# A change to a kernel

A Trainium2 kernel in raw Bass. Each change is traced through the code before it is run; then its result is given, and at the end why.

## The inputs

The reference program's inputs, by name, type and shape:

~~~text
x: float32 [4, 512, 256]
ctx_1024: float32 [4, 64, 256]
L0_attn_w_q: float32 [256, 256]
L0_attn_w_k: float32 [256, 256]
L0_attn_w_v: float32 [256, 256]
L0_attn_w_o: float32 [256, 256]
L0_xattn_wq: float32 [256, 256]
L0_xattn_bq: float32 [256]
L0_xattn_wk: float32 [256, 256]
L0_xattn_bk: float32 [256]
L0_xattn_wv: float32 [256, 256]
L0_xattn_bv: float32 [256]
L0_xattn_wo: float32 [256, 256]
L0_xattn_bo: float32 [256]
L0_ffn_router_w: float32 [8, 256]
L0_ffn_w1: float32 [8, 1024, 256]
L0_ffn_w2: float32 [8, 256, 1024]
~~~

## The kernel

This version passes the check below. Parts that the changes do not touch are left out, as marked.

~~~python
from contextlib import ExitStack
import concourse.bass as bass
from concourse import mybir
F32 = mybir.dt.float32
BF16 = mybir.dt.bfloat16
F32R = mybir.dt.float32r
I32 = mybir.dt.int32
U32 = mybir.dt.uint32
ALU = mybir.AluOpType
ACT = mybir.ActivationFunctionType
AX = mybir.AxisListType
P = 128
NB, S, D = 4, 512, 256
H, HD = 16, 16
SC = 64
T = NB * S
# ... lines 17 to 19 left out
NE, FF = 8, 1024
KF = FF // P
HG = 4
NU = H // HG
VW = 32
# ... lines 25 to 34 left out
NSLOT = (2 * T) // P + NE - 1
PAD_BLOCK = NE * CAP
EARLY = 2 * (NB - 1) * S // P - NE + 1
assert EARLY * P <= 2 * (NB - 1) * S - NE * (P - 1) + P - 1
META_GROUPS = ((0, 1), (1, 4), (4, 8), (8, 12), (12, EARLY), (EARLY, 20), (20, 24), (24, 28), (28, 32), (32, 36), (36, NSLOT))
assert all(hi == lo for (_, hi), (lo, _) in zip(META_GROUPS, META_GROUPS[1:]))
# ... lines 41 to 66 left out
MAXW = 3 * H
# ... lines 68 to 73 left out
def decoder_layer(nc, x, xT, ctxT, wqT, wkT, wvT, woT, xwq, xbq, xwk, xbk, xwv, xbv, xwo, xbo,
                  rwT, w1T, w2T, out):
    ctx = ExitStack()
    KB = 1024
    BASE = 16512
    R_CONST = BASE
    R_Q = R_CONST + 11 * KB + 768
    R_K = R_Q + 64 * KB
    R_V = R_K + 64 * KB
    R_O = R_V + 16 * KB
    R_P = R_O + 32 * KB
    R_END = R_P + 20 * KB
    assert R_END <= nc.sbuf_usable_end, (R_END, nc.sbuf_usable_end)
    place = {}
    def sb(name, cols, dt, region, rows=P):
        width = cols * (2 if dt == BF16 else 4)
        at = place.get(region, region)
        place[region] = at + (width + 31) // 32 * 32
        return nc.alloc_sbuf_tensor_at(name, [rows, cols], dt, offset=at)
    def sem(name):
        return ctx.enter_context(nc.semaphore(name))
    def ds(start, n):
        return slice(start, start + n) if isinstance(start, int) else bass.ds(start, n)
# ... lines 97 to 108 left out
    numbers = sb("numbers", NSLOT, F32, R_CONST, 1)
# ... lines 110 to 120 left out
    more = sb("more", NE, F32, R_CONST)
    base = sb("base", NE, BF16, R_CONST)
    pos = sb("pos", QT * NE, F32, R_CONST)
    prod = sb("prod", 2 * QT * NE, F32, R_CONST)
    slot = [sb(f"slot{i}", 2 * QT, U32, R_CONST) for i in range(2)]
    cnt = sb("cnt", NE, F32, R_CONST, 1)
    ntile = sb("ntile", NE, F32, R_CONST, 1)
    done_early = sb("done_early", NE + 1, F32, R_CONST, 1)
    room = sb("room", NE, F32, R_CONST, 1)
    spare = sb("spare", NE, F32, R_CONST, 1)
    ends = sb("ends", NE, F32, R_CONST, 1)
    wide = sb("wide", NSLOT * NE, F32, R_CONST, 1)
    wide2 = sb("wide2", NSLOT * NE, F32, R_CONST, 1)
    planf = [sb(f"planf{i}", NSLOT, F32, R_CONST, 1) for i in range(3)]
    plan = [sb(f"plan{i}", NSLOT, I32, R_CONST, 1) for i in range(2)]
    nmx = [sb(f"nmx{i}", HG * QT, F32, R_CONST) for i in range(2)]
    mres = [sb(f"mres{i}", HG * QT, F32, R_CONST) for i in range(2)]
    m3 = [sb(f"m3_{i}", M3W, BF16, R_CONST) for i in range(2)]
    mT = [sb(f"mT{i}", P, BF16, R_CONST, 3 * HG * QT) for i in range(2)]
    assert place[R_CONST] <= R_Q
    qst = sb("qst", NB * H * S, BF16, R_Q, MROWS)
    kst = sb("kst", KBUF * HB * S, BF16, R_K, MROWS)
    vall = sb("vall", NT * D, F32, R_V)
    W_REG = R_K + 32 * KB
    place[W_REG] = W_REG
    parts = [[sb(f"parts{i}{n}", 3 * S, BF16, W_REG) for n in "qk"] for i in range(2)]
    tmp = [[sb(f"tmp{i}{n}", S, F32, W_REG) for n in "qk"] for i in range(2)]
    wq_s = sb("wq_s", KD * D, F32, W_REG)
    wk_s = sb("wk_s", KD * D, F32, W_REG)
    wv_s = sb("wv_s", KD * D, F32, W_REG)
    wq_p = sb("wq_p", KD * D, F32, W_REG)
    wk_p = sb("wk_p", KD * D, F32, W_REG)
    assert place[W_REG] <= R_K + 64 * KB
    place[R_Q] = R_Q + 48 * KB
    xTb = [sb(f"xTb{b}", KD * S, F32, R_Q) for b in range(NB)]
    assert place[R_Q] <= R_K
    oT = sb("oT", NB * NU * S, F32, R_O)
    probs = [sb(f"probs{i}", S, F32, R_P) for i in range(8)]
    vu = [sb(f"vu{i}", QT * HG * VW, F32, R_P) for i in range(2)]
    wn = D * KD
    place[R_V] = R_V
    xr = sb("xr", NT * D, F32, R_V)
    LATE = R_K + 32 * KB
    place[LATE] = LATE
    wo_s = sb("wo_s", wn, F32, LATE)
    xwq_s = sb("xwq_s", wn, F32, LATE)
    xwo_s = sb("xwo_s", wn, F32, LATE)
    bo_s = sb("bo_s", D, F32, LATE)
    rw_s = sb("rw_s", KD * NE, F32, LATE)
    bq_s = sb("bq_s", KD, F32, LATE)
    bk_s = sb("bk_s", KD, F32, LATE)
    bq4_s = sb("bq4_s", KD, F32, LATE)
    kept = place[LATE]
    xwk_s = sb("xwk_s", wn, F32, LATE)
    xwv_s = sb("xwv_s", wn, F32, LATE)
    ctx_s = sb("ctx_s", wn, F32, LATE)
    bv_s = sb("bv_s", D, F32, LATE)
    assert place[LATE] <= R_K + 48 * KB
    place[LATE] = kept
    ybuf2 = [sb(f"ybuf2_{i}", D, F32, LATE) for i in range(QT)]
    xTs2 = sb("xTs2", KD * S, F32, LATE)
# ... lines 182 to 187 stand in the diff
        place[R_Q + 8 * KB * e] = R_Q + 8 * KB * e
    k2h = [sb(f"k2h{m}", KW, F32R, R_K) for m in range(KD)]
    k2l = [sb("k2l0", KW, F32R, R_K), at_expert(5, "k2l1", KW, F32R)]
    v2bd = at_expert(2, "v2bd", NB * NP * 2 * VW, F32)
    v2all = at_expert(3, "v2all", NB * D, F32)
    q2t = at_expert(3, "q2t", KD * S, F32)
    qh = sb("qh", KD * S, F32R, R_K)
    ql = sb("ql", KD * S, F32R, R_K)
    assert place[R_K] <= LATE
# ... lines 197 to 202 stand in the diff
    mres2 = sb("mres2", H * QT, F32, R_P)
    m32 = sb("m32", QT * MAXW, BF16, R_P)
    mT2 = sb("mT2", S, BF16, R_P, MAXW)
    assert place[R_P] <= R_END
    Y_REG = R_K + 48 * KB
    osb = [sb(f"osb{i}", D, F32, Y_REG) for i in range(2)]
    o2 = [sb(f"o2_{i}", D, F32, Y_REG) for i in range(2)]
    ybuf = [[sb(f"ybuf{i}", D, F32, Y_REG) for i in range(QT)], ybuf2]
    xTs = [sb("xTs", KD * S, F32, Y_REG), xTs2]
    pick = sb("pick", NP * P, BF16, Y_REG, MAXW)
    mine = sb("mine", HB, F32, Y_REG)
    rec = [sb(f"rec{i}", H, F32, Y_REG) for i in range(2)]
    bst = [[sb(f"bst{ph}_{i}", 6, F32, Y_REG) for i in range(QT)] for ph in range(2)]
    mv = [sb(f"mv{ph}", 2 * QT, F32, Y_REG) for ph in range(2)]
    ve = [sb(f"ve{ph}", QT, F32, Y_REG) for ph in range(2)]
    nm = [sb(f"nm{ph}", QT, F32, Y_REG) for ph in range(2)]
# ... lines 219 to 225 stand in the diff
    w1c = [sb(f"w1c{i}", KD * FF, F32, R_O) for i in range(2)]
    hidT = [sb(f"hidT{i}", FF, F32, R_O) for i in range(2)]
    xt = [sb(f"xt{i}", D, F32, R_O) for i in range(2)]
    xtT = [sb(f"xtT{i}", D, F32, R_O) for i in range(2)]
    yw = [sb(f"yw{i}", D, F32, R_O) for i in range(2)]
    mt = sb("mt", 2 * NSLOT, F32, R_O)
    fst = [sb(f"fst{i}", 6, F32, R_O) for i in range(NT)]
    fmv = sb("fmv", 2 * NT, F32, R_O)
    fve = sb("fve", NT, F32, R_O)
    fnm = sb("fnm", NT, F32, R_O)
    frs = sb("frs", NT, F32, R_O)
    fmr = sb("fmr", NT, F32, R_O)
    assert place[R_O] <= R_P
    ps = ctx.enter_context(nc.psum_tensor("ps", [P, 8, 512], F32))
    scr = [nc.dram_tensor(f"scr{n}", [NHB, 3, P, S], BF16).ap() for n in "qk"]
    x2d = nc.dram_tensor("x2d", [T, D], F32).ap()
    acc = nc.dram_tensor("acc", [T, D], F32).ap()
    metas = nc.dram_tensor("metas", [(PAD_BLOCK + 1) * P, 2], F32).ap()
    s_w = [sem(f"w{n}_loaded") for n in "qkv"]
    s_pad = sem("pad_ready")
    s_padded = sem("metas_padded")
    s_late = sem("late_weights_loaded")
    s_xr = [sem(f"residual_loaded_{b}") for b in range(NB)]
    s_c = sem("ctx_proj_ready")
    s_k2t = sem("k2_ready")
    s_k2p = sem("k2_parts_ready")
    s_k2h = sem("k2_high_blocks_ready")
    s_k2l = sem("k2_low_blocks_ready")
    s_v2 = sem("v2_ready")
    s_v2set = sem("v2_blocks_set")
    s_v2bd = sem("v2_blocks_ready")
    s_bq4 = sem("bq_scaled")
    s_fill = sem("constants_step")
    s_tp1 = sem("o_turned")
    s_rec = sem("sum_inverse")
    s_on = sem("o_normed")
    s_tp2 = sem("o_back")
    s_o2 = sem("o_copied")
    s_op = sem("out_proj")
    s_y = sem("residual_sum")
    s_bn = sem("stats")
    s_mv = sem("mean_var")
    s_ve = sem("var_eps_and_mean")
    s_pow = sem("rstd")
    s_rstd = sem("rstd_and_shift")
    s_xn = sem("x_normed")
    s_tp3 = sem("x_turned")
    s_xTs = sem("x_turned_copied")
    s_q2 = sem("q2_proj_ready")
    s_q2t = sem("q2_ready")
    s_qh = sem("q2_high_ready")
    s_ql = sem("q2_low_ready")
    s_m2r = sem("max2_scores_ready")
    s_m2f = sem("max2_scores_used")
    s_m2s = sem("max2_split_step")
    s_m2p = sem("max2_parts_ready")
    s_m2t = sem("max2_turned")
    s_m2c = sem("max2_copied")
    s_e2 = sem("scores2_ready")
    s_exp2 = sem("probs2_ready")
    s_pv2 = sem("pv2_done")
    s_oev2 = sem("o2_ready")
    s_xb = sem("bias_added")
    s_x2 = [sem("x2_stored"), sem("acc_stored")]
    s_x2l = [sem("x2_last_stored"), sem("acc_last_stored")]
    s_lg = sem("logits_ready")
    s_rx = sem("router_exp_ready")
    s_rt = sem("routing_step")
    s_pos = sem("positions_ready")
    s_slot = sem("slots_ready")
    s_disp = [sem(f"metas_scattered_{i}") for i in range(2)]
    s_cnt = sem("count_matmul_ready")
    s_plan = sem("plan_step")
    s_planned = sem("plan_ready")
    s_we = sem("expert_weights_loaded")
    s_mt = [sem(f"meta_loaded_{n}") for n in range(len(META_GROUPS))]
    s_g = [sem(f"x_gathered_{n}") for n in range(2)]
    s_tpx = sem("tile_x_turned")
# ... lines 304 to 309 stand in the diff
    s_sc = sem("outputs_added")
    s_fin = [sem(f"sums_loaded_{b}") for b in range(NB)]
    s_fs = sem("final_stats")
    s_fa = sem("final_mean_var")
    s_fm = sem("final_shift_ready")
    s_fv = sem("final_var_eps")
    s_xt0 = sem("gather_buffers_cleared")
    s_fr = sem("final_rstd_ready")
    s_fn = sem("final_normed")
    s_fl = sem("final_normed_last")
    s_out = sem("output_stored")
    s_xT = [sem(f"xT_loaded_{b}") for b in range(NB)]
    s_ident = sem("ident_ready")
    s_const = sem("const_ready")
    s_p1 = sem("part1_ready")
    s_p2 = sem("part2_ready")
    s_p3 = [sem(f"part3_ready_{n}") for n in range(2)]
    s_st = [[sem(f"{n}_parts_stored_{i}") for n in "qk"] for i in range(2)]
    s_stack = [sem(f"stacks_loaded_{n}") for n in range(2)]
    s_ones = sem("ones_rows_loaded")
    s_turn = sem("weight_columns_sorted")
    s_mready = sem("ring_ready")
    s_mfree = sem("ring_used")
    s_msplit = sem("max_split_step")
    s_m3 = sem("max_parts_ready")
    s_mrow = [sem("max_rows_even_loaded"), sem("max_rows_odd_loaded")]
    s_e = sem("scores_ready")
    s_exp = sem("probs_ready")
    s_pv = sem("pv_done")
    s_oev = sem("o_ready")
    s_vu = sem("v_unit_ready")
    def bank(n, k=1):
        return ps[:, n:n + k, :].rearrange("p a b -> p (a b)")
    FILLED = 21
    LG_STEP, SEL_STEP, POS_STEP, RT = 2, 17, 18, 21
    def slot_meta(t, c):
        return mt[:, 2 * t + c:2 * t + c + 1]
    block = ctx.enter_context(nc.Block())
    def ready(*use):
        return RING[use] + 1
    def ring_bank(*use):
        return RING[use] % 4
    def q_cols(w, h):
        return (w * HG + h) * S
    def k_cols(w, h):
        return (w * HG + h) % (KBUF * HB) * S
    def tiles_of(ph, b):
        return QT * E_AT[ph, b]
    def rows_of(ph, b):
        return QT * X_AT[ph, b]
    def router_bank(b):
        return 1 if b < NB - 1 else 7
    def ring2(i):
        return 6 - i % 2
    def third_part(engine, hb, qk):
        part = parts[hb % 2][qk]
        engine.tensor_tensor(part[:, 2 * S:3 * S], tmp[hb % 2][qk][:, :], part[:, S:2 * S],
                             ALU.subtract).then_inc(s_p3[hb % 2], 1)
    @block.sync
    def _(sp):
        def load_x(b):
            sp.dma_start(xTb[b][:, :].rearrange("p (k n) -> p k n", k=KD),
# ... lines 372 to 451 left out
        def load_expert(e):
            sp.dma_start(wexp[:, ds(e * EW, KF * D)].rearrange("p (k n) -> p k n", k=KF),
                         w2T[ds(e, 1)].rearrange("e (k p) n -> p (e k) n", p=P)).then_inc(s_we, 16)
# ... lines 455 to 472 left out
        def load_w1(t, j):
            e = sp.value_load(plan[0][0:1, ds(t, 1)], min_val=0, max_val=NE - 1)
            if not (isinstance(t, int) and t < 2):
                sp.wait_ge(s_mm1, t - 1)
            sp.dma_start(w1c[j % 2][:, :].rearrange("p (k f) -> p k f", k=KD),
                         w1T[ds(e, 1)].rearrange("e (k p) f -> p (e k) f", p=P)).then_inc(s_w1c[j % 2], 16)
        sp.wait_ge(s_on, NE_TILES)
        sp.wait_ge(s_planned, 1)
        sp.wait_ge(s_disp[0], 16 * 2 * QT * 2)
        sp.wait_ge(s_disp[1], 16 * 2 * QT)
        def load_meta(t, group):
            row = sp.value_load(plan[1][0:1, ds(t, 1)], min_val=0, max_val=PAD_BLOCK * P)
            sp.dma_start(mt[:, 2 * t:2 * t + 2], metas[ds(row, P), :]).then_inc(s_mt[group], 16)
# ... lines 486 to 494 left out
        for t in range(2, NSLOT):
            load_w1(t, t)
            for group, (lo, hi) in enumerate(META_GROUPS):
                if lo == EARLY and t == EARLY - 5:
                    sp.wait_ge(s_planned, 2)
# ... lines 500 to 502 left out
        sp.wait_ge(s_sc, 16 * NSLOT)
# ... lines 504 to 512 left out
    def _(pool):
# ... lines 514 to 528 left out
        def copy(to, of, start=0):
            v = one[start:start + of.shape[0], :]
            for _ in of.shape[2:]:
                v = v.unsqueeze(1)
            return pool.tensor_tensor(to, of, v.to_broadcast(list(of.shape)), ALU.mult)
# ... lines 534 to 553 left out
        def max_parts(w):
# ... lines 555 to 560 left out
            pool.tensor_tensor(rs[:, :], mx[:, :], out3[:, 0, :], ALU.subtract).then_inc(s_msplit, 1)
# ... lines 562 to 564 left out
            pool.tensor_tensor(out3[:, 2, :], rs[:, :], out3[:, 1, :], ALU.subtract).then_inc(s_m3, 1)
# ... lines 566 to 591 left out
        for m, step, n, start in ((first_row, T, NE, 0), (steps, P, CAP, 0), (numbers, 1, NSLOT, 0), (falling, -1, NE, NE), (steps1, P, CAP, P)):
# ... lines 593 to 607 left out
        assert filled[0] == FILLED
# ... lines 609 to 663 left out
        def known(t):
            return (NB - 1) * S if t < EARLY else T
# ... lines 666 to 692 left out
        for t in range(NSLOT):
            if t + 3 == EARLY:
                for k in range(2):
                    pool.wait_ge(s_x2l[k], 16)
            if t + 3 < NSLOT:
# ... lines 698 to 708 left out
    def _(act):
        def part1(hb, qk):
# ... lines 711 to 713 left out
            act.activation(parts[hb % 2][qk][:, 0:S], ps[:, ring_bank("qk"[qk], hb), :], ACT.Copy,
                           scale=SCALE if qk == 0 else 1.0).then_inc(s_p1, 1)
        def part2(hb, qk):
            act.wait_ge(s_mfree, ready("qk"[qk], hb))
            act.activation(parts[hb % 2][qk][:, S:2 * S], tmp[hb % 2][qk][:, :], ACT.Copy).then_inc(s_p2, 1)
        def copy_o2(ph, b, t):
            n = tiles_of(ph, b) + t
            act.wait_ge(s_tp2, n + 1)
            act.activation(o2[n % 2][:, :], ps[:, 2, 0:D], ACT.Copy).then_inc(s_o2, 1)
# ... lines 723 to 746 left out
        def copy_xT(ph, b, pair):
# ... lines 748 to 752 left out
            act.activation(xTs[ph][:, :].rearrange("p (k t) -> p k t", k=KD)[:, :, 2 * P * pair:2 * P * (pair + 1)],
                           ps[:, 4, :].rearrange("p (k t) -> p k t", k=KD), ACT.Copy).then_inc(s_xTs, 1)
# ... lines 755 to 765 left out
        def q2_high(b):
            act.wait_ge(s_q2t, KD * (b + 1))
            act.activation(qh[:, :], q2t[:, :], ACT.Copy).then_inc(s_qh, 1)
# ... lines 769 to 773 left out
        def o2_out(b, g):
            act.wait_ge(s_pv2, NU * b + g + 1)
            act.activation(oT[:, (NU * b + g) * S:(NU * b + g + 1) * S], ps[:, 7, :], ACT.Copy).then_inc(s_oev2, 1)
# ... lines 777 to 808 left out
            if e2 is not None:
                copy_o2(1, e2, 1)
            if x is not None:
                exp2(x, 2)
                exp2(x, 3)
                o2_out(x, 0)
            if e2 is not None:
                copy_o2(1, e2, 2)
            if x is not None:
                exp2(x, 4)
                exp2(x, 5)
                o2_out(x, 1)
            if e2 is not None:
                copy_o2(1, e2, 3)
            if x is not None:
                exp2(x, 6)
                exp2(x, 7)
                o2_out(x, 2)
            q2_high(n)
            if x is not None:
                o2_out(x, 3)
            if e2 is not None:
                normalise(1, e2)
        for n in range(NB):
            stage(n)
        def last_cross():
            copy_xT(1, 1, 0)
            copy_xT(1, 1, 1)
            copy_o2(1, 2, 0)
            copy_o2(1, 2, 1)
            copy_o2(1, 2, 2)
            router_exp(1)
            copy_o2(1, 2, 3)
            exp2(3, 0)
            exp2(3, 1)
            normalise(1, 2)
            exp2(3, 2)
            exp2(3, 3)
            copy_xT(1, 2, 0)
            copy_xT(1, 2, 1)
            o2_out(3, 0)
            exp2(3, 4)
            exp2(3, 5)
            o2_out(3, 1)
            exp2(3, 6)
            exp2(3, 7)
            o2_out(3, 2)
            router_exp(2)
            o2_out(3, 3)
        last_cross()
        for t in range(QT):
            copy_o2(1, 3, t)
        normalise(1, 3)
        def copy_xtT(t, j):
            act.wait_ge(s_tpx, t + 1)
            act.activation(xtT[j % 2][:, :], ps[:, 6, 0:D], ACT.Copy).then_inc(s_xtT, 1)
        copy_xtT(0, 0)
        copy_xT(1, 3, 0)
        copy_xT(1, 3, 1)
        copy_xtT(1, 1)
        router_exp(3)
        act.activation(ahead[:, 2:3], ahead[:, 1:2], ACT.Gelu)
# ... lines 871 to 888 stand in the diff
                           scale=frs[:, n:n + 1]).then_inc(s_fn, 1)
    @block.vector
    def _(dve):
        def rest_of_part1(hb, qk):
            dve.wait_ge(s_p1, 2 * hb + qk + 1)
            if hb >= 2:
                dve.wait_ge(s_p3[hb % 2], hb // 2 * 2)
            dve.scalar_tensor_tensor(
                out=tmp[hb % 2][qk][:, :], in0=ps[:, ring_bank("qk"[qk], hb), :],
                scalar=SCALE if qk == 0 else 1.0, in1=parts[hb % 2][qk][:, 0:S],
                op0=ALU.mult, op1=ALU.subtract).then_inc(s_mfree, 1)
        def v_out(b, i):
            dve.wait_ge(s_mready, ready("v", b, i))
            dve.tensor_copy(vall[:, (b * QT + 2 * i) * D:(b * QT + 2 * i + 2) * D],
                            ps[:, ring_bank("v", b, i), :]).then_inc(s_mfree, 1)
        def row_max(w, k):
            if k == 0 and w >= 2:
                dve.wait_ge(s_m3, w + 1)
            dve.wait_ge(s_mready, ready("max", w, k))
            dve.tensor_reduce(nmx[w % 2][:, k:k + 1], ps[:, ring_bank("max", w, k), :], AX.X, ALU.max,
                              negate=True).then_inc(s_mfree, 1)
        def max_T(w):
            dve.wait_ge(s_mready, ready("turn", w))
            if w >= 2:
                dve.wait_ge(s_mrow[w % 2], 48 * (w // 2) + 16 * (w % 2))
            dve.tensor_copy(mT[w % 2][:, :],
                            ps[:, ring_bank("turn", w), :].bitcast(BF16)[0:3 * HG * QT, 0:P]).then_inc(s_mfree, 1)
        def unit_maxima(w):
            for k in range(MT):
                row_max(w, k)
                if k == QK_AT and w - 2 in Q_IN:
                    rest_of_part1(Q_IN[w - 2], 0)
                if k == QK_AT and w - 2 in K_IN:
                    rest_of_part1(K_IN[w - 2], 1)
                if k == V_AT and w - 2 in V_IN:
                    v_out(*V_IN[w - 2])
                if w > 0 and k == (FIRST_TURN_AT if w == 1 else TURN_AT):
                    max_T(w - 1)
        for qk, (w_s, w_p) in enumerate(((wq_s, wq_p), (wk_s, wk_p))):
            dve.wait_ge(s_w[qk], 16)
            dve.tensor_copy(w_p[:, :].rearrange("p (a d h) -> p a d h", d=HD, h=HB),
                            w_s[:, :].rearrange("p (a h d) -> p a d h", d=HD, h=HB)).then_inc(s_turn, 1)
        for qk in range(2):
            rest_of_part1(0, qk)
        for qk in range(2):
            dve.wait_ge(s_p2, qk + 1)
            third_part(dve, 0, qk)
        for qk in range(2):
            rest_of_part1(1, qk)
        for i in range(2):
            v_out(0, i)
        for qk in range(2):
            rest_of_part1(2, qk)
        for i in range(2):
            v_out(1, i)
        for qk in range(2):
            rest_of_part1(3, qk)
        for w in range(2):
            unit_maxima(w)
        def context_v():
            dve.wait_ge(s_c, 1)
            dve.wait_ge(s_late, 16 * 11)
            dve.tensor_tensor(v2all[:, :].rearrange("p (b n) -> p b n", b=NB), bank(0, 2).rearrange("p (b n) -> p b n", b=NB),
                              bv_s[:, :].unsqueeze(1).to_broadcast([P, NB, D]), ALU.add).then_inc(s_v2, 1)
            dve.tensor_scalar(bq4_s[:, :], bq_s[:, :], SCALE, None, ALU.mult).then_inc(s_bq4, 1)
        def context_k():
# ... lines 955 to 961 left out
            dve.tensor_tensor(k2tl[:, :], k2t[:, :], k2th[:, :], ALU.subtract).then_inc(s_k2p, 1)
# ... lines 963 to 1017 left out
        def q2_low(b):
            dve.wait_ge(s_qh, b + 1)
            dve.tensor_tensor(ql[:, :], q2t[:, :], qh[:, :], ALU.subtract).then_inc(s_ql, 1)
# ... lines 1021 to 1025 left out
        def max2_parts(b):
# ... lines 1027 to 1031 left out
            dve.tensor_tensor(mres2[:, :], nmx2[:, :], out3[:, :, 0], ALU.subtract).then_inc(s_m2s, 1)
# ... lines 1033 to 1035 left out
            dve.tensor_tensor(out3[:, :, 2], mres2[:, :], out3[:, :, 1], ALU.subtract).then_inc(s_m2p, 1)
# ... lines 1037 to 1053 left out
        def router_logits(b):
            assert done[0] == RT * b
# ... lines 1056 to 1059 left out
            assert done[0] == RT * b + LG_STEP
# ... lines 1061 to 1072 left out
        def second_choice(b):
# ... lines 1074 to 1076 left out
            assert done[0] == RT * b + SEL_STEP
        def slots(b):
            dve.wait_ge(s_pos, b + 1)
            step(dve.tensor_tensor(v3(pos), ps[:, router_bank(b), 64:64 + QT * NE].rearrange("p (t e) -> p t e", e=NE),
                                   over_tiles(first_row[:, :]), ALU.add))
            assert done[0] == RT * b + POS_STEP
            step(dve.tensor_tensor(prod[:, :].rearrange("p (k a) -> p k a", k=2), top[:, :].rearrange("p (k a) -> p k a", k=2),
                                   pos[:, :].unsqueeze(1).to_broadcast([P, 2, QT * NE]), ALU.mult))
            if b >= 2:
                dve.wait_ge(s_disp[b % 2], 16 * 2 * QT * (b // 2))
            with nc.allow_low_precision(reason="row numbers are whole"):
                dve.tensor_reduce(slot[b % 2][:, :], prod[:, :].rearrange("p (a e) -> p a e", e=NE), AX.X, ALU.add).then_inc(s_slot, 1)
            step(dve.tensor_reduce(more[:, :], sel[:, :].rearrange("p (t e) -> p e t", e=NE), AX.X, ALU.add))
            step(dve.tensor_tensor(base[:, :], base[:, :], more[:, :], ALU.add))
            assert done[0] == RT * (b + 1)
# ... lines 1092 to 1103 left out
        def slot_plan(lo, hi, skipped):
# ... lines 1105 to 1112 left out
            plan_step(dve.tensor_copy(plan[0][:, lo:hi], planf[0][:, 0:n]))
# ... lines 1114 to 1118 left out
            dve.tensor_copy(plan[1][:, lo:hi], planf[2][:, 0:n]).then_inc(s_planned, 1)
        def plan_early():
# ... lines 1121 to 1127 left out
            slot_plan(0, EARLY, 0.0)
            plan_step(dve.tensor_tensor(room[:, :], ntile[:, :], ends[:, :], ALU.subtract))
            plan_step(dve.tensor_scalar(room[:, :], room[:, :], float(EARLY), 0.0, ALU.add, ALU.max))
            plan_step(dve.tensor_tensor(done_early[:, 0:NE], room[:, :], ntile[:, :], ALU.min))
        def plan_rest():
# ... lines 1133 to 1137 left out
            plan_step(dve.tensor_tensor(room[:, :], ntile[:, :], done_early[:, 0:NE], ALU.subtract))
# ... lines 1139 to 1141 left out
            slot_plan(EARLY, NSLOT, done_early[:, 0:1])
        def stage(n):
# ... lines 1144 to 1177 left out
                max2_T(x)
            if r is not None:
                choose(r, 0)
            if e2 is not None:
                norm_o(1, e2, 1)
            if r is not None:
                second_choice(r)
            if e2 is not None:
                norm_o(1, e2, 2)
                add_residual(1, e2, 0)
            if r is not None:
                slots(r)
            if e2 is not None:
                norm_o(1, e2, 3)
                add_residual(1, e2, 1)
                add_residual(1, e2, 2)
                add_residual(1, e2, 3)
            q2_low(n)
        for n in range(NB):
            stage(n)
        def last_cross():
            norm_o(1, 2, 0)
            row_max2(3, 0)
            row_max2(3, 1)
            norm_o(1, 2, 1)
            row_max2(3, 2)
            row_max2(3, 3)
            router_logits(1)
            norm_o(1, 2, 2)
            add_residual(1, 2, 0)
            row_max2(3, 4)
            row_max2(3, 5)
            probabilities(1)
            norm_o(1, 2, 3)
            add_residual(1, 2, 1)
            row_max2(3, 6)
            row_max2(3, 7)
            max2_parts(3)
            choose(1, 0)
            add_residual(1, 2, 2)
            add_residual(1, 2, 3)
            max2_T(3)
            second_choice(1)
            slots(1)
            router_logits(2)
            probabilities(2)
            choose(2, 0)
            second_choice(2)
        def last_end():
            norm_o(1, 3, 0)
            slots(2)
            norm_o(1, 3, 1)
            plan_early()
            norm_o(1, 3, 2)
            add_residual(1, 3, 0)
            norm_o(1, 3, 3)
            for t in range(1, QT):
                add_residual(1, 3, t)
        last_cross()
        last_end()
        router_logits(3)
# ... lines 1239 to 1256 stand in the diff
            dve.wait_ge(s_fin[b], 16)
            for n in tiles:
                dve.bn_stats(fst[n][:, :], xr[:, n * D:(n + 1) * D]).then_inc(s_fs, 1)
            dve.wait_ge(s_fs, QT * (b + 1))
            for n in tiles:
                dve.bn_aggr(fmv[:, 2 * n:2 * n + 2], fst[n][:, :]).then_inc(s_fa, 1)
            dve.wait_ge(s_fa, QT * (b + 1))
            mean, var = (fmv[:, :].rearrange("p (t c) -> p t c", c=2)[:, sl, c] for c in range(2))
            dve.tensor_scalar(fve[:, sl], var, EPS, None, ALU.add).then_inc(s_fv, 1)
            dve.tensor_scalar(fnm[:, sl], mean, -1.0, None, ALU.mult).then_inc(s_fv, 1)
        dve.wait_ge(s_fm, NB)
        for n in range(NT - QT, NT):
            dve.tensor_scalar(xr[:, n * D:(n + 1) * D], xr[:, n * D:(n + 1) * D], frs[:, n:n + 1], fmr[:, n:n + 1],
                              ALU.mult, ALU.add).then_inc(s_fl, 1)
    @block.tensor
    def _(pe):
        def ring_free(*use):
            n = RING[use]
            if n >= 4:
                pe.wait_ge(s_mfree, n - 3)
        def max_half(w, k):
            h, qt = k // QT, k % QT
            ring_free("max", w, k)
            pe.matmul(ps[:, ring_bank("max", w, k), :], qst[0:ROWS, q_cols(w, h) + qt * P:q_cols(w, h) + (qt + 1) * P],
                      kst[0:ROWS, k_cols(w, h):k_cols(w, h) + S], start=True, stop=True).then_inc(s_mready, 1)
        def max_turn(w):
            pe.wait_ge(s_m3, w + 3)
            ring_free("turn", w)
            pe.transpose(ps[:, ring_bank("turn", w), :].bitcast(BF16)[0:M3W, 0:P], m3[w % 2][:, :],
                         identb[:, :]).then_inc(s_mready, 1)
        def project(hb, qk):
            b, m = hb // 2, hb % 2
            if m == 0 and qk == 0:
                pe.wait_ge(s_xT[b], 16)
            if hb == 0:
                pe.wait_ge(s_turn, qk + 1)
            ring_free("qk"[qk], hb)
            for k in range(KD):
                mm = pe.matmul(ps[:, ring_bank("qk"[qk], hb), :],
                               (wq_p, wk_p)[qk][:, k * D + m * P:k * D + (m + 1) * P],
                               xTb[b][:, k * S:(k + 1) * S], start=(k == 0), stop=(k == KD - 1))
            mm.then_inc(s_mready, 1)
        def project_v(b, i):
            if (b, i) == (0, 0):
                pe.wait_ge(s_w[2], 16)
            ring_free("v", b, i)
            for half in range(2):
                for k in range(KD):
                    t = k * S + (2 * i + half) * P
                    mm = pe.matmul(ps[:, ring_bank("v", b, i), half * D:(half + 1) * D], xTb[b][:, t:t + P],
                                   wv_s[:, k * D:(k + 1) * D], start=(k == 0), stop=(k == KD - 1))
            mm.then_inc(s_mready, 1)
        for hb in range(4):
            if hb >= 2:
                for i in range(2):
                    project_v(hb - 2, i)
            for qk in range(2):
                project(hb, qk)
        pe.wait_ge(s_ident, 3)
        def next_half(w, k):
            if k == 0 and w % 2 == 0:
# ... lines 1318 to 1337 left out
        def pv(u, kt):
# ... lines 1339 to 1342 left out
            for h in range(HG):
                mm = pe.matmul(ps[VW * h:VW * (h + 1), 7, :],
                               vu[u % 2][:, (kt * HG + h) * VW:(kt * HG + h + 1) * VW],
                               probs[(kt % 2) * HG + h][:, :], start=(kt == 0), stop=(kt == QT - 1))
            mm.then_inc(s_pv, 1)
        def turn_o(ph, b, t):
# ... lines 1349 to 1352 left out
            for g in range(NU):
                at = (b * NU + g) * S + t * P
                mm = pe.transpose(ps[:, 0, g * P:(g + 1) * P], oT[:, at:at + P], identf[:, :])
            mm.then_inc(s_tp1, 1)
        def turn_back(ph, b, t):
# ... lines 1358 to 1360 left out
            for k in range(KD):
                mm = pe.transpose(ps[:, 2, k * P:(k + 1) * P], osb[n % 2][:, k * P:(k + 1) * P], identf[:, :])
            mm.then_inc(s_tp2, 1)
        def out_proj(ph, b, t):
# ... lines 1365 to 1368 left out
            for k in range(KD):
                mm = pe.matmul(ps[:, 3, 0:D], o2[n % 2][:, k * P:(k + 1) * P],
                               (wo_s, xwo_s)[ph][:, k * D:(k + 1) * D], start=(k == 0), stop=(k == KD - 1))
            mm.then_inc(s_op, 1)
# ... lines 1373 to 1408 left out
        def context_v():
            pe.wait_ge(s_late, 16 * 11)
            pe.wait_ge(s_mfree, ready("turn", NUN - 1))
            for i in range(2):
                for b in range(NB):
                    for k in range(KD):
                        mm = pe.matmul(ps[i * SC:(i + 1) * SC, b // 2, (b % 2) * D:(b % 2 + 1) * D],
                                       ctx_s[:, k * NB * SC + b * SC:k * NB * SC + (b + 1) * SC],
                                       xwv_s[:, k * D:(k + 1) * D], start=(k == 0), stop=(k == KD - 1))
            mm.then_inc(s_c, 1)
        def context_k():
            for m in range(KD):
                for k in range(KD):
                    mm = pe.matmul(ps[:, 2, m * NB * SC:(m + 1) * NB * SC], xwk_s[:, k * D + m * P:k * D + (m + 1) * P],
                                   ctx_s[:, k * NB * SC:(k + 1) * NB * SC], start=(k == 0), stop=(k == KD - 1))
            mm.then_inc(s_c, 1)
        for u in range(NUN):
            unit(u)
        def turn_x(ph, b, pair):
# ... lines 1428 to 1430 left out
            for i in range(2):
                n = QT * b + 2 * pair + i
                for k in range(KD):
                    mm = pe.transpose(ps[:, 4, k * 2 * P + i * P:k * 2 * P + (i + 1) * P],
                                      xr[:, n * D + k * P:n * D + (k + 1) * P], identf[:, :])
            mm.then_inc(s_tp3, 1)
        def q2_proj(b, m):
# ... lines 1438 to 1442 left out
            for k in range(KD):
                mm = pe.matmul(ps[:, ring2(m), :], xwq_s[:, k * D + m * P:k * D + (m + 1) * P],
                               xTs[0][:, k * S:(k + 1) * S], start=(k == 0), stop=(k == KD - 1))
            mm.then_inc(s_q2, 1)
        def max2_tile(b, i):
# ... lines 1448 to 1452 left out
            high, low = qh[:, at:at + P], ql[:, at:at + P]
            pe.matmul(ps[:, ring2(i), :], high, k2h[m][:, keys], start=True, stop=False)
            pe.matmul(ps[:, ring2(i), :], high, k2l[m][:, keys], start=False, stop=False)
            pe.matmul(ps[:, ring2(i), :], low, k2h[m][:, keys], start=False, stop=True).then_inc(s_m2r, 1)
        def max2_turn(b):
            pe.wait_ge(s_m2p, b + 1)
            pe.wait_ge(s_oev2, NU * b)
            for t in range(QT):
                mm = pe.transpose(ps[:, 7, :].bitcast(BF16)[0:MAXW, t * P:(t + 1) * P], m32[:, t * MAXW:(t + 1) * MAXW],
                                  identb[:, :])
            mm.then_inc(s_m2t, 1)
        def exp2_tile(b, p):
# ... lines 1465 to 1470 left out
            high, low = qh[:, m * S:(m + 1) * S], ql[:, m * S:(m + 1) * S]
            pe.matmul(ps[:, ring2(p), :], k2h[m][:, at:at + P], high, start=True, stop=False)
            pe.matmul(ps[:, ring2(p), :], k2h[m][:, at:at + P], low, start=False, stop=False)
            pe.matmul(ps[:, ring2(p), :], k2l[m][:, at:at + P], high, start=False, stop=False)
            pe.matmul(ps[:, ring2(p), :], pick[:, p * P:(p + 1) * P], mT2[:, :], start=False, stop=True).then_inc(s_e2, 1)
        def pv2(b, g):
            pe.wait_ge(s_exp2, NP * b + 2 * g + 2)
            pe.wait_ge(s_oev2, NU * b + g)
            for i in range(2):
                p = 2 * g + i
                mm = pe.matmul(ps[2 * VW * i:2 * VW * (i + 1), 7, :],
                               v2bd[:, (b * NP + p) * 2 * VW:(b * NP + p + 1) * 2 * VW], probs2[p][:, :], start=True, stop=True)
            mm.then_inc(s_pv2, 1)
        def logits(b, tiles):
# ... lines 1485 to 1487 left out
            for t in tiles:
                for k in range(KD):
                    mm = pe.matmul(ps[:, router_bank(b), t * NE:(t + 1) * NE], xTs[1][:, k * S + t * P:k * S + (t + 1) * P],
                                   rw_s[:, k * NE:(k + 1) * NE], start=(k == 0), stop=(k == KD - 1))
            mm.then_inc(s_lg, 1)
# ... lines 1493 to 1568 left out
            turn_x(1, 1, 0)
            turn_x(1, 1, 1)
            end_step(1, 2, 0)
            max2_tile(3, 0)
            max2_tile(3, 1)
            end_step(1, 2, 1)
            max2_tile(3, 2)
            max2_tile(3, 3)
            logits(1, range(QT))
            end_step(1, 2, 2)
            max2_tile(3, 4)
            max2_tile(3, 5)
            end_step(1, 2, 3)
            max2_tile(3, 6)
            max2_tile(3, 7)
            end_step(1, 2, 4)
            end_step(1, 2, 5)
            max2_turn(3)
            exp2_tile(3, 0)
            exp2_tile(3, 1)
            positions(1)
            exp2_tile(3, 2)
            exp2_tile(3, 3)
            turn_x(1, 2, 0)
            pv2(3, 0)
            turn_x(1, 2, 1)
            exp2_tile(3, 4)
            exp2_tile(3, 5)
            pv2(3, 1)
            exp2_tile(3, 6)
            logits(2, range(QT))
            exp2_tile(3, 7)
            pv2(3, 2)
            pv2(3, 3)
        def count(b, at, col):
            pe.wait_ge(s_rt, RT * (b + 1))
            pe.matmul(ps[:, at, col:col + NE], onesb[:, :], base[:, :], start=True, stop=True).then_inc(s_cnt, 1)
        for n in range(NB):
            stage(n)
        last_cross()
        end_step(1, 3, 0)
        positions(2)
        end_step(1, 3, 1)
        count(2, 6, 0)
        for step in range(2, QT + 2):
            end_step(1, 3, step)
        def turn_tile(t, j, turn):
            pe.wait_ge(s_g[j % 2], 16 * (turn + 1))
            if not (isinstance(t, int) and t == 0):
                pe.wait_ge(s_xtT, t)
            for k in range(KD):
                mm = pe.transpose(ps[:, 6, k * P:(k + 1) * P], xt[j % 2][:, k * P:(k + 1) * P], identf[:, :])
            mm.then_inc(s_tpx, 1)
        def hidden(t, j, turn):
            pe.wait_ge(s_w1c[j % 2], 16 * (turn + 1))
            pe.wait_ge(s_xtT, t + 1)
            if not (isinstance(t, int) and t < 2):
                pe.wait_ge(s_h, t - 1)
            for f in range(KF):
                for k in range(KD):
                    mm = pe.matmul(ps[:, 2 * (j % 2) + f // 4, f % 4 * P:(f % 4 + 1) * P],
                                   w1c[j % 2][:, k * FF + f * P:k * FF + (f + 1) * P], xtT[j % 2][:, k * P:(k + 1) * P],
# ... lines 1631 to 1643 stand in the diff
            if not (last and t + 1 >= NSLOT):
                hidden(t + 1, j + 1, 2 * i + (j + 1) // 2)
            if not (last and t + 2 >= NSLOT):
                turn_tile(t + 2, j, 2 * i + j // 2 + 1)
            expert_out(t, j)
        pe.wait_ge(s_planned, 1)
        pe.wait_ge(s_y, NE_TILES)
        pe.wait_ge(s_o2, NE_TILES)
        turn_tile(0, 0, 0)
        turn_x(1, 3, 0)
        turn_x(1, 3, 1)
        pe.wait_ge(s_rt, RT * (NB - 1))
        hidden(0, 0, 0)
        turn_tile(1, 1, 0)
# ... lines 1658 to 1664 stand in the diff
        tile(1, 1, 0)
# ... lines 1666 to 1676 stand in the diff
            tile(t, t % 4, t // 4)
    ctx.close()
def kernel(x, ctx_1024, L0_attn_w_q, L0_attn_w_k, L0_attn_w_v, L0_attn_w_o, L0_xattn_wq, L0_xattn_bq, L0_xattn_wk,
           L0_xattn_bk, L0_xattn_wv, L0_xattn_bv, L0_xattn_wo, L0_xattn_bo, L0_ffn_router_w, L0_ffn_w1, L0_ffn_w2):
    import numpy as np
    import concourse.bacc as bacc
    from concourse.bass_utils import run_bass_kernel_spmd
    x = np.asarray(x)
    rows = x.reshape(T, D)
    arrays = {
        "x": rows, "xT": rows.T, "ctxT": np.asarray(ctx_1024).reshape(NB * SC, D).T,
        "wqT": np.asarray(L0_attn_w_q).T, "wkT": np.asarray(L0_attn_w_k).T,
        "wvT": np.asarray(L0_attn_w_v).T, "woT": np.asarray(L0_attn_w_o).T,
        "xwq": L0_xattn_wq, "xbq": np.asarray(L0_xattn_bq).reshape(KD, P).T, "xwk": L0_xattn_wk, "xbk": np.asarray(L0_xattn_bk).reshape(KD, P).T,
        "xwv": L0_xattn_wv, "xbv": L0_xattn_bv, "xwo": L0_xattn_wo, "xbo": L0_xattn_bo,
        "rwT": np.asarray(L0_ffn_router_w).T, "w1T": np.asarray(L0_ffn_w1).transpose(0, 2, 1),
        "w2T": np.asarray(L0_ffn_w2).transpose(0, 2, 1),
    }
    arrays = {f"in_{n}": np.ascontiguousarray(a) for n, a in arrays.items()}
    nc = bacc.Bacc("TRN2", target_bir_lowering=False, num_devices=1)
    args = {n[3:]: nc.dram_tensor(n, a.shape, mybir.dt.from_np(a.dtype), kind="ExternalInput").ap()
            for n, a in arrays.items()}
    args["out"] = nc.dram_tensor("out_rows", [T, D], F32, kind="ExternalOutput").ap()
    decoder_layer(nc, **args)
    got = run_bass_kernel_spmd(nc, [arrays], core_ids=[0]).results[0]["out_rows"]
    return got.reshape(x.shape)
~~~

## The check

Each version is built for the chip and then run in the instruction-level simulator with its race detector on. The run must end, and the outputs must be finite and agree with the reference within bounds. A version can fail by a data race, a semaphore race, a deadlock, NaN or inf, wrong values, a read of memory that it has not written, or a refusal by the build. The simulator fills memory that was never written with NaN and refuses most reads of bytes that still belong to an earlier tile.

## Change 1, to the kernel above

~~~diff
--- before.py
+++ after.py
@@ -182,6 +182,7 @@
     assert place[LATE] <= R_K + 48 * KB
     def at_expert(e, name, cols, dt, rows=P):
         return sb(name, cols, dt, R_Q + 8 * KB * e, rows)
+    EW = KF * D
     KW = NB * HB * SC
     place[R_K] = R_K
     for e in range(2, NE):
@@ -197,6 +198,13 @@
     k2t = at_expert(4, "k2t", KD * NB * SC, F32)
     k2th = at_expert(4, "k2th", KD * NB * SC, F32R)
     k2tl = at_expert(4, "k2tl", KD * NB * SC, F32R)
+    place[R_K], place[R_P] = R_K, R_P
+    w2h = [sb(f"w2h{i}", EW, F32R, R_K) for i in range(2)]
+    w2l = [sb(f"w2l{i}", EW, F32R, R_K) for i in range(2)]
+    assert place[R_K] <= LATE
+    hidh = [sb(f"hidh{i}", FF, F32R, R_P) for i in range(2)]
+    hidl = [sb(f"hidl{i}", FF, F32R, R_P) for i in range(2)]
+    assert place[R_P] <= R_END
     place[R_P] = R_P
     probs2 = [sb(f"probs2_{i}", S, F32, R_P) for i in range(NP)]
     nmx2 = sb("nmx2", H * QT, F32, R_P)
@@ -219,7 +227,6 @@
     rstd = [sb(f"rstd{ph}", QT, F32, Y_REG) for ph in range(2)]
     nmr = [sb(f"nmr{ph}", QT, F32, Y_REG) for ph in range(2)]
     assert place[Y_REG] <= R_K + 64 * KB
-    EW = KF * D
     place[R_Q] = R_Q
     wexp = sb("wexp", NE * EW, F32, R_Q)
     place[R_O] = R_O
@@ -304,6 +311,10 @@
     s_xtT = sem("tile_x_copied")
     s_mm1 = sem("hidden_ready")
     s_h = sem("gelu_ready")
+    s_hh = sem("gelu_high_ready")
+    s_hl = sem("gelu_low_ready")
+    s_wh = sem("w2_high_ready")
+    s_wl = sem("w2_low_ready")
     s_w1c = [sem(f"w1_loaded_{k}") for k in range(2)]
     s_mm2 = sem("expert_out_ready")
     s_yw = sem("weighted_out_ready")
@@ -871,18 +882,45 @@
         def gelu(t, j):
             act.wait_ge(s_mm1, t + 1)
             if not (isinstance(t, int) and t < 2):
+                act.wait_ge(s_hl, t - 1)
+            act.activation(hidT[j % 2][:, :], bank(2 * (j % 2), 2), ACT.Gelu).then_inc(s_h, 1)
+        def gelu_high(t, j):
+            act.wait_ge(s_h, t + 1)
+            if not (isinstance(t, int) and t < 2):
                 act.wait_ge(s_mm2, t - 1)
-            act.activation(hidT[j % 2][:, :], bank(2 * (j % 2), 2), ACT.Gelu).then_inc(s_h, 1)
+            act.activation(hidh[j % 2][:, :], hidT[j % 2][:, :], ACT.Copy).then_inc(s_hh, 1)
+        def w2_high(t, j):
+            e = act.value_load(plan[0][0:1, ds(t, 1)], min_val=0, max_val=NE - 1)
+            if not (isinstance(t, int) and t < 2):
+                act.wait_ge(s_mm2, t - 1)
+            act.activation(w2h[j % 2][:, :], wexp[:, ds(e * EW, EW)], ACT.Copy).then_inc(s_wh, 1)
+        act.wait_ge(s_planned, 1)
+        act.wait_ge(s_we, 16 * NE)
+        w2_high(0, 0)
         gelu(0, 0)
-        with act.Fori(0, NSLOT // 4) as i:
+        gelu_high(0, 0)
+        w2_high(1, 1)
+        def slot_front(t, j):
+            last = isinstance(t, int)
+            if not (last and t + 1 >= NSLOT):
+                gelu(t + 1, j + 1)
+            if not (last and t + 2 >= NSLOT):
+                copy_xtT(t + 2, j + 2)
+            if not (last and t + 1 >= NSLOT):
+                gelu_high(t + 1, j + 1)
+            if not (last and t + 2 >= NSLOT):
+                w2_high(t + 2, j + 2)
+        for t in range(4):
+            slot_front(t, t)
+        with act.Fori(1, EARLY // 4 - 1) as i:
             for j in range(4):
-                gelu(4 * i + j + 1, j + 1)
-                copy_xtT(4 * i + j + 2, j + 2)
+                slot_front(4 * i + j, j)
+        act.wait_ge(s_planned, 2)
+        with act.Fori(EARLY // 4 - 1, NSLOT // 4) as i:
+            for j in range(4):
+                slot_front(4 * i + j, j)
         for t in range(NSLOT // 4 * 4, NSLOT):
-            if t + 1 < NSLOT:
-                gelu(t + 1, t + 1)
-            if t + 2 < NSLOT:
-                copy_xtT(t + 2, t + 2)
+            slot_front(t, t)
         for n in range(NT - QT):
             act.wait_ge(s_fm, n // QT + 1)
             act.activation(xr[:, n * D:(n + 1) * D], xr[:, n * D:(n + 1) * D], ACT.Identity, bias=fmr[:, n:n + 1],
@@ -1239,18 +1277,36 @@
         probabilities(3)
         choose(3, 0)
         second_choice(3)
-        slots(3)
         def weigh(t):
             dve.wait_ge(s_mm2, t + 1)
             if t >= 2:
                 dve.wait_ge(s_sc, 16 * (t - 1))
             dve.tensor_scalar(yw[t % 2][:, :], ps[:, 4 + t % 2, 0:D], slot_meta(t, 1), None, ALU.mult).then_inc(s_yw, 1)
+        def gelu_low(t):
+            dve.wait_ge(s_hh, t + 1)
+            if t >= 2:
+                dve.wait_ge(s_mm2, t - 1)
+            dve.tensor_tensor(hidl[t % 2][:, :], hidT[t % 2][:, :], hidh[t % 2][:, :], ALU.subtract).then_inc(s_hl, 1)
+        def w2_low(t):
+            e = dve.value_load(plan[0][0:1, t:t + 1], min_val=0, max_val=NE - 1)
+            dve.wait_ge(s_wh, t + 1)
+            dve.tensor_tensor(w2l[t % 2][:, :], wexp[:, ds(e * EW, EW)], w2h[t % 2][:, :], ALU.subtract).then_inc(s_wl, 1)
+        w2_low(0)
+        gelu_low(0)
+        slots(3)
+        w2_low(1)
+        gelu_low(1)
         for group, (lo, hi) in enumerate(META_GROUPS):
             dve.wait_ge(s_mt[group], 16 * (hi - lo))
             for t in range(lo, hi):
                 weigh(t)
+                if t + 2 < NSLOT:
+                    w2_low(t + 2)
+                    gelu_low(t + 2)
                 if t == 1:
                     plan_rest()
+                if t + 2 == EARLY - 1:
+                    dve.wait_ge(s_planned, 2)
         for b in range(NB):
             tiles = range(QT * b, QT * (b + 1))
             sl = slice(QT * b, QT * (b + 1))
@@ -1631,13 +1687,16 @@
                                    start=(k == 0), stop=(k == KD - 1))
             mm.then_inc(s_mm1, 1)
         def expert_out(t, j):
-            e = pe.value_load(plan[0][0:1, ds(t, 1)], min_val=0, max_val=NE - 1)
-            pe.wait_ge(s_h, t + 1)
             if not (isinstance(t, int) and t < 2):
                 pe.wait_ge(s_yw, t - 1)
+            pe.wait_ge(s_hl, t + 1)
+            pe.wait_ge(s_wl, t + 1)
             for f in range(KF):
-                mm = pe.matmul(ps[:, 4 + j % 2, 0:D], hidT[j % 2][:, f * P:(f + 1) * P],
-                               wexp[:, ds(e * EW + f * D, D)], start=(f == 0), stop=(f == KF - 1))
+                high, low = (of[j % 2][:, f * P:(f + 1) * P] for of in (hidh, hidl))
+                w_high, w_low = (of[j % 2][:, f * D:(f + 1) * D] for of in (w2h, w2l))
+                pe.matmul(ps[:, 4 + j % 2, 0:D], high, w_high, start=(f == 0), stop=False)
+                pe.matmul(ps[:, 4 + j % 2, 0:D], high, w_low, start=False, stop=False)
+                mm = pe.matmul(ps[:, 4 + j % 2, 0:D], low, w_high, start=False, stop=(f == KF - 1))
             mm.then_inc(s_mm2, 1)
         def tile(t, j, i):
             last = isinstance(t, int)
@@ -1658,7 +1717,6 @@
         logits(3, range(QT))
         hidden(1, 1, 0)
         pe.wait_ge(s_xTs, 2 * len(E_ORDER))
-        pe.wait_ge(s_we, 16 * NE)
         expert_out(0, 0)
         turn_tile(2, 0, 1)
         positions(3)
@@ -1666,11 +1724,7 @@
         count(3, 7, 128)
         for j in range(2, 4):
             tile(j, j, 0)
-        with pe.Fori(1, EARLY // 4) as i:
-            for j in range(4):
-                tile(4 * i + j, j, i)
-        pe.wait_ge(s_planned, 2)
-        with pe.Fori(EARLY // 4, NSLOT // 4) as i:
+        with pe.Fori(1, NSLOT // 4) as i:
             for j in range(4):
                 tile(4 * i + j, j, i)
         for t in range(NSLOT // 4 * 4, NSLOT):
~~~

### Trace

1. The hunks in order.
- `EW = KF * D` moves up; it is 2048.
- `w2h`, `w2l` (two F32R tiles each) go at `R_K`, and `hidh`, `hidl` (two each) go at `R_P`, over earlier tenants.
- Four semaphores are added: `s_hh`, `s_hl`, `s_wh`, `s_wl`.
- ACT: `gelu` now waits on `s_hl`. `gelu_high`, `w2_high` and `slot_front` are new, as are waits on `s_planned` and `s_we`, and the loop is split.
- DVE: `slots(3)` moves behind `w2_low(0)`, `gelu_low(0)`. Both run two tiles ahead of `weigh`, and a wait on `s_planned` 2 appears at t = 14.
- PE: `expert_out` does three F32R matmuls per `f` from the new tiles. Its expert load, its waits on `s_h`, `s_we` and `s_planned` 2, and one loop boundary go.

2. Space. One `w2` tile is 2048 × 4 = 8192 bytes. Four make 32768, so `place[R_K]` equals `LATE` and the assert holds with equality. The `hid` tiles are 4096 bytes each, 16384 in all, inside the 20 KB of `R_P`. `place[R_P] = R_P` follows, so `probs2` starts where it did. No printed line allocates from `R_K` afterwards.

3. Are the old tenants of `R_K` finished? `KW` is 4·8·64 = 2048, so `w2h[0]`, `w2h[1]`, `w2l[0]` cover `k2h0`, `k2h1`, `k2l0`, and `w2l[1]` covers `qh` and `ql`. Their last readers are `max2_tile(3, ·)` and `exp2_tile(3, ·)` on PE. ACT passes `o2_out(3, 3)`, which waits `s_pv2` at its last value, before `w2_high(0, 0)`. The matmul carrying that increment comes after the exp2 matmuls, and the Trainium skill's tensor engine page says matmuls start and complete in program order. DVE's first `w2l` write waits `s_wh`, so it inherits the order.

4. `R_P`: `hidh` and `hidl` lie over `probs2[0..7]` (8 × 2 KB). The last reader is `pv2(3, 3)`, and the same `s_pv2` wait covers `gelu_high(0, 0)`. `gelu_low(0)` waits `s_hh`, which follows it. `nmx2`, `mres2`, `m32` and `mT2` begin past 16 KB and are untouched.

5. Constants: `EARLY` = 3072/128 − 8 + 1 = 17, and `NSLOT` = 32 + 7 = 39. ACT trips: ints 0..3, then `Fori(1, 3)` gives 4..11, `Fori(3, 9)` gives 12..35, then 36, 37, 38. At t = 36 it does gelu 37, copy 38, high 37, w2 38. At 37 it does gelu 38 and high 38. At 38 it does nothing. With the prologue, each of the 39 tiles gets one gelu, one high, one w2. `j + 1` and `j + 2` keep the parity of t + 1 and t + 2.

6. Does ACT read `plan[0]` before it is written? The trip t = 11 reads column 13, below 17. Column 17 is first read at t = 15, after `act.wait_ge(s_planned, 2)`. Columns 0..16 follow `s_planned` 1. The late plan writes columns 17..38 only, so ACT cannot collide with it.

7. DVE loads `plan[0]` into a register without waiting on `s_planned` before `w2_low(0)`. The Vector page warns that a same-engine read after write needs a semaphore. The write is `plan_step(dve.tensor_copy(plan[0]...))`. The body of `plan_step` is left out. Its argument is already issued when it is called, and dependent chains such as `room` written then read through it need their wait inside it. Further steps also follow before `s_planned`. For columns 17 and up, the wait at t = 14 precedes `w2_low(17)` at t = 15. The danger is therefore covered as far as the printed lines show.

8. Buffer reuse at t = 10.
- `w2_high(10)` waits `s_mm2` 9, so `expert_out(8)` is done. That matmul waited `s_wl` 9, so `w2_low(8)` has read `w2h[0]`.
- `w2_low(10)` waits `s_wh` 11, behind that same `s_mm2` 9.
- `gelu(10)` waits `s_hl` 9, so `gelu_low(8)` has read `hidT[0]`, and `s_hl` 9 follows `s_hh` 9.
- `gelu_high(10)` and `gelu_low(10)` both wait `s_mm2` 9.
- PE waits `s_hl` 11 and `s_wl` 11 for all four operands.

Nothing is left unordered.

9. `wexp` lost its wait on PE, but PE no longer reads it. ACT waits `s_we` at 16·8, the full count. DVE reads `wexp` behind `s_wh`. `hidden` still waits `s_h`, so ACT's PSUM reads of banks 0..3 precede the overwrite.

10. Deadlock at the start. PE does `hidden(0)`, `turn_tile(1)`, `logits(3)`, `hidden(1)`, then `expert_out(0)`, which needs `s_hl` 1 and `s_wl` 1. ACT passes `router_exp(3)`, whose logits precede that point, then supplies `s_wh` 1, `s_h` 1, `s_hh` 1. DVE gives `s_wl` 1 and `s_hl` 1 before `slots(3)`. `slots(3)` needs `positions(3)`, issued after `expert_out(0)`; had it stayed in front, a cycle would exist, but the move opens it. The expert load waits are left out. Before, PE held `positions(3)` behind `s_we`, so those loads could not depend on `slots(3)`.

11. Next, `gelu_low(1)` waits `s_hh` 2, which follows `copy_xtT(2)` in `slot_front(0)`. That needs `turn_tile(2)`, in front of `positions(3)`. `w2_high(2)` needs `s_mm2` 1, done. PE's `tile(1)` gets `s_hl` 2 after `slots(3)`, which needs nothing from it. `count(3)` then needs the steps of `slots(3)`.

12. Steady state: DVE after `weigh(t)` waits `s_hh` t + 3, behind `copy_xtT(t + 3)` and `turn_tile(t + 3)`. The gather of t + 3 stands in the pool's trip t; at worst it follows the scatter of t − 1, which needs `weigh(t − 1)`, already issued. PE's `tile(t + 1)` puts `hidden(t + 2)` and `turn_tile(t + 3)` in front of `expert_out(t + 1)`, whose `s_hl` t + 2 came one trip before. At t = 1, `plan_rest` follows `gelu_low(3)`, which needs `hidden(3)` in `tile(2)`, after `count(3)`; that is free. ACT's wait for `s_planned` 2 at t = 12 needs DVE only at t = 1. No cycle closes.

13. Legality and values. ACT Copy to F32R and DVE F32 minus F32R to F32R are the forms of `q2_high` and `q2_low`, both on SBUF at partition 0, so the quadrant hazard does not arise. The slice end is 7·2048 + 2048 = `NE * EW`. Output is 256 fp32 columns, within a bank. `start` is set only on the first matmul of f = 0, `stop` only on the last of f = 7. High·high, high·low and low·high drop only the low·low term, which is small.

14. Weighing: no fault was found. The riskiest access is DVE's register load of `plan[0]`, closed by the `plan_step` chain and `dve.wait_ge(s_planned, 2)`. Next comes the overlay of `R_K`, closed by `act.wait_ge(s_pv2, NU * b + g + 1)`. What remains is the unseen expert load order. The forecast is that the version passes.

Verdict before the run: it passes the check (chance of passing: 85 in 100).

### Result

The version passed the check.

## Why change 1 passed

A near version deadlocked:

~~~text
DeadlockException: Deadlock detected!
simulate(): machine quiescent with 9 timeline(s) still parked — deadlock:
  Core 0: PE waits for DVE, DVE waits for PE.
  The program has branches, so an instruction said to be still to come may never run.
  Core 0: PE is stuck at I-8869 (EventSemaphore, just before kernel.py:1697): gelu_low_ready (Sem183) is 0 and must be >= 1. DVE I-5236 (TensorTensor, kernel.py:1290) would add 1, but comes 11 instructions after I-5208, where DVE is stuck; 38 more instructions would add to it.
[cut]
~~~

From that version to this one:

~~~diff
--- before.py
+++ after.py
@@ -1278,5 +1278,4 @@
         choose(3, 0)
         second_choice(3)
-        slots(3)
         def weigh(t):
             dve.wait_ge(s_mm2, t + 1)
@@ -1295,4 +1294,5 @@
         w2_low(0)
         gelu_low(0)
+        slots(3)
         w2_low(1)
         gelu_low(1)
~~~

The new version could most easily have broken at the start of the expert phase, where DVE and PE each feed the other. On PE, `expert_out(0, 0)` stands in front of `positions(3)`, and it now waits `pe.wait_ge(s_hl, t + 1)` and `pe.wait_ge(s_wl, t + 1)`. DVE's `slots(3)` begins with `dve.wait_ge(s_pos, b + 1)`. So the increments that `w2_low(0)` and `gelu_low(0)` make must be issued by DVE before `slots(3)`.

In this version they are: `slots(3)` stands after `gelu_low(0)`, and neither call needs `positions(3)`.

The near version differs only in that place, with `slots(3)` right after `second_choice(3)`. Its message has PE stuck with `gelu_low_ready` at 0 where 1 is needed, and DVE I-5236 (TensorTensor) still 11 instructions behind I-5208, where DVE is stuck. I-5208 is likely the `s_pos` wait; the message does not name it. PE never reaches `positions(3)`, so neither side can move.

The rule comes from the code and the message: each engine's stream stops at an unmet wait, so the increment another engine needs must not stand behind a wait that depends on an instruction behind that other engine's own wait.

The trace in hindsight. The forecast was right. Step 10 decided it: it said of `slots(3)` "had it stayed in front, a cycle would exist", and the near run shows that cycle. On recount `EARLY` 17, `NSLOT` 39, the ACT trips, 32768 bytes at `R_K`, and the waits at t = 10 and 14 all agree.

Steps 7, 10 and 12 leaned on left-out lines: 7 on the body of `plan_step`, 10 on the order of the expert loads, and 12 on the place of the pool's gathers. The pass settles 10 and 12 as to deadlock in the simulator. It also shows that no race was reported for the `plan[0]` loads of step 7, without settling what the chip does there.

To carry over. When a change makes one engine wait for new work from another, list for both queues what stands in front of each new increment, and check that no wait there depends on an instruction behind the new wait.
